# A change to a kernel

A Trainium2 kernel in raw Bass. Each change is traced through the code before it is run; then its result is given, and at the end why.

## The inputs

The reference program's inputs, by name, type and shape:

~~~text
x: float32 [4, 512, 512]
ctx_2048: float32 [4, 1024, 512]
L0_xattn_Wq: float32 [512, 512]
L0_xattn_Wg: float32 [512, 512]
L0_xattn_bg: float32 [512]
L0_xattn_Wkv: float32 [1024, 512]
L0_xattn_Wo: float32 [512, 512]
L0_ffn_Wr: float32 [512, 8]
L0_ffn_We: float32 [8, 512, 512]
L0_ffn_be: float32 [8, 512]
~~~

## The kernel

This version passes the check below. Parts that the changes do not touch are left out, as marked.

~~~python
from contextlib import ExitStack
import concourse.bass as bass
from concourse import mybir
F32 = mybir.dt.float32
F32R = mybir.dt.float32r
BF16 = mybir.dt.bfloat16
U32 = mybir.dt.uint32
I32 = mybir.dt.int32
ALU = mybir.AluOpType
ACT = mybir.ActivationFunctionType
AX_X = mybir.AxisListType.X
P = 128
HEADS = 16
ATTN_EPS = 1e-6
NORM_EPS = 1e-5
def xattn_moe_kernel(nc, x, ctx_in, wq_t, wg_t, bg, wkv_t, wo_t, wr, we, be, out):
    B, L, D = x.shape
    S = ctx_in.shape[1]
    E = we.shape[0]
    KT = D // P
    ST = S // P
    TT = L // P
    G = D // P
    HG = HEADS // G
    HD = D // HEADS
    CW = P + HG
    HC = HD + 1
    assert L == D == 512 and ST == 8 and TT == KT == 4 and E == 8
    GROUP_TILES = ((B - 1) * TT, TT)
    ROWS = [n * P + P for n in GROUP_TILES]
    TILES = [2 * n + E - 1 for n in GROUP_TILES]
    FIRST = [0, TILES[0]]
    M_ALL = sum(TILES)
    NQ = B * TT
    xs_dram = [nc.dram_tensor(f"xs{g}", [E * ROWS[g], D], F32, kind="Internal").ap() for g in range(2)]
    y_dram = [nc.dram_tensor(f"y{g}", [TILES[g] * P, D], F32, kind="Internal").ap() for g in range(2)]
    wx_dram = nc.dram_tensor("we_halves", [E, P, 2 * KT * D], F32, kind="Internal").ap()
    x2_dram = nc.dram_tensor("x2_rows", [B * L, D], F32, kind="Internal").ap()
    out_rows = out.rearrange("b l d -> (b l) d")
    with ExitStack() as stack:
        def sb(name, shape, dt=F32):
            return stack.enter_context(nc.sbuf_tensor(name, shape, dt))
        def sem(name):
            return stack.enter_context(nc.semaphore(name))
        R = sb("R", [P, 2 * E, KT, D], F32R)
        WK, WV, WQ, WG, WO = range(5)
        W_AT = [2, 4, 6, 8, 12]
        def w_hi(n):
            return R[:, W_AT[n], :, :]
        def w_lo(n):
            return R[:, W_AT[n] + 1, :, :]
# ... lines 52 to 61 left out
        x_raw = wraw[:, 1, :, :]
        e_raw = wraw[:, 0, :, :]
        BUF = 4 * D + G * 2 * CW + 2 * D
        buf = sb("buf", [P, BUF])
        ctx_raw = buf[:, 0:4 * D].rearrange("p (s t d) -> p s t d", s=2, t=2)
        vones = buf[:, 4 * D:4 * D + 2 * G * CW].rearrange("p (s g c) -> p s g c", s=2, g=HEADS)
        expk = buf[:, 4 * D + 2 * G * CW:BUF].rearrange("p (s d) -> p s d", s=2)
        expq = expk
        be_all = buf[:, 0:E * D].rearrange("p (e d) -> p e d", e=E)
        khat = sb("khat", [P, 2, D])
        xs_raw = khat
        kvbd = sb("kvbd", [P, G, CW])
        zeros = sb("zeros", [P, D])
        bias = sb("bias", [P, D])
        y_sb = [kvbd[:, :, :].rearrange("p g c -> p (g c)")[:, 0:D], zeros[:, :]]
        num = sb("num", [P, 2, D])
        qhat = sb("qhat", [P, G, L])
        x2T = qhat[:, :, :].rearrange("p t (k c) -> p t k c", k=KT)
        gate = sb("gate", [P, TT, D])
        x2 = gate
        w_raw += [gate[:, :, :], qhat[:, :, :], w_raw[0]]
        normed = sb("normed", [P, 2, D])
        xn = [normed[:, 0, :], normed[:, 1, :], num[:, 0, :], num[:, 1, :]]
        yg = [(qhat[:, 0, :], qhat[:, 1, :]), (qhat[:, 2, :], qhat[:, 3, :]), (xn[0], xn[1]), (xn[2], xn[3])]
        x2r = wraw[:, :, :, :].rearrange("p s t d -> p (s t) d")
        ident = sb("ident", [P, P])
        before = sb("before", [P, P], BF16)
        ones = sb("ones", [P, P], BF16)
        full = [num[:, 0, 0:P], num[:, 0, P:2 * P]]
        mask = sb("mask", [P, CW])
        wr_sb = sb("wr_sb", [P, KT, E])
        iota8 = sb("iota8", [P, E])
        iota_t = sb("iota_t", [P, max(TILES)])
        steps = sb("steps", [P, max(GROUP_TILES)])
        below = sb("below", [P, E, E])
        stats = sb("stats", [P, 6])
        mv = sb("mv", [P, 2, TT, 2])
        rstd = sb("rstd", [P, 2, TT])
        mhalf = sb("mhalf", [P, TT])
        shift = sb("shift", [P, 2, TT])
        den = sb("den", [P, 2, HEADS])
        z = sb("z", [P, 2, HEADS])
        lg = sb("lg", [P, E])
        top = sb("top", [P, E])
        gap = sb("gap", [P, 1])
        egap = sb("egap", [P, 1])
        total = sb("total", [P, 1])
        idx8 = sb("idx8", [P, E], U32)
        idf = sb("idf", [P, TT, E])
        both = sb("both", [P, 2, E])
        members = sb("members", [P, 2, E], BF16)
        w_top = sb("w_top", [P, 2])
        pos = sb("pos", [P, E])
        prod = sb("prod", [P, 2, E])
        rank_t = sb("rank_t", [P, 2])
        run = sb("run", [P, 2, E])
        onehot = sb("onehot", [P, NQ, 2, E])
        rank = sb("rank", [P, NQ, 2])
        wts = sb("wts", [P, NQ, 2])
        yslot = sb("yslot", [P, NQ, 2])
        xidx = sb("xidx", [P, TT, 2], U32)
        gidx = sb("gidx", [P, 4, 2], U32)
        nt = sb("nt", [P, 1 + E])
        tb = sb("tb", [P, E])
        last_t = sb("last_t", [P, 1])
        tile_t = sb("tile_t", [P, max(TILES)])
        tile_e = sb("tile_e", [P, max(TILES)])
        tile_b = sb("tile_b", [P, max(TILES)])
        tile_expert = sb("tile_expert", [P, M_ALL], I32)
        tile_row = sb("tile_row", [P, M_ALL], I32)
        pad_row = sb("pad_row", [P, 2, E], I32)
        tp = [stack.enter_context(nc.psum_tensor(f"tp{i}", [P, KT, P], F32)) for i in range(2)]
        pj = [stack.enter_context(nc.psum_tensor(f"pj{i}", [P, D], F32)) for i in range(4)]
        kvb = [stack.enter_context(nc.psum_tensor(f"kvb{i}", [P, D], F32)) for i in range(2)]
        late_z = [a[:, :].rearrange("p (k c) -> p k c", k=KT) for a in kvb]
        kvp = kvb[0][:, 0:G * HC].rearrange("p (g c) -> p g c", g=G)
        w_loaded = [sem(f"w_loaded{i}") for i in range(2 * 4 + 3)]
        ctx_first = sem("ctx_first")
        small_loaded, x_loaded, be_loaded = sem("small_loaded"), sem("x_loaded"), sem("be_loaded")
        ctx_loaded = [sem(f"ctx_loaded{i}") for i in range(2)]
        x2_stored = sem("x2_stored")
        scattered = [sem(f"scattered{i}") for i in range(TT)]
        padded = [sem(f"padded{g}") for g in range(2)]
        xs_loaded = [sem(f"xs_loaded{i}") for i in range(2)]
        y_stored = [sem(f"y_stored{i}") for i in range(2)]
        gathered = [sem(f"gathered{i}") for i in range(4)]
        x2r_loaded = [sem(f"x2r_loaded{i}") for i in range(2)]
        x2r_late = [sem(f"x2r_late{i}") for i in range(4)]
        out_stored = [sem(f"out_stored{i}") for i in range(4)]
        e_loaded = [sem(f"e_loaded{i}") for i in range(2)]
        wx_loaded = [sem(f"wx_loaded{e}") for e in range(1, E)]
        wx_low, wx_stored = sem("wx_low"), sem("wx_stored")
        consts, zeroed = sem("consts"), sem("zeroed")
        w_high, w_low = sem("w_high"), sem("w_low")
        e_high, we_ready = sem("e_high"), sem("we_ready")
        planned = sem("planned")
        half_combined = sem("half_combined")
        gidx_done, combined = sem("gidx_done"), sem("combined")
        dve_step, pool_step = sem("dve_step"), sem("pool_step")
        dve_passed, pool_passed = sem("dve_passed"), sem("pool_passed")
        PER = {
            "t_c": ST, "h_c": ST, "l_c": ST, "t_x": TT, "h_x": TT, "l_x": TT, "t_a": TT, "h_a": TT, "l_a": TT,
            "t_z": TT, "h_z": TT, "k": ST, "v": ST, "kv": ST, "q": G, "g": TT, "at": TT, "wo": TT,
            "logit": TT, "prefix": TT, "expk": ST, "khat": ST, "v_copied": ST, "kvbd": 1,
            "expq": G, "qhat": G, "biased": TT, "gate": TT, "mean_x": 1, "scale_x": 1, "xn": TT, "ag": TT,
            "x2": TT, "mean_x2": TT, "scale_x2": TT, "x2n": TT, "logit_copied": TT, "gap": TT, "egap": TT, "picked": TT,
            "ranked": TT, "slot": TT,
        }
        SEMS = {name: sem(name) for name in PER}
        def nth(name, b, i):
            return (b + 1) * PER[name] + i + 1
        MOE = {name: sem(name) for name in ("t_m", "h_m", "l_m", "m_done", "y_copied")}
        FIRST_TILE = 0
        def mth(m):
            return m + 3
        KEYS = []
        turn_before = {1: ("z", 0), 2: ("z", 1), 3: ("z", 2), 4: ("z", 3), 6: ("x", 0), 7: ("x", 1)}
        logits = {1: 0, 2: 1, 3: 2, 4: 3}
        prefixes = {2: 0, 3: 1, 4: 2, 5: 3}
        for i in range(ST):
            KEYS += [("T", *turn_before[i])] if i in turn_before else []
            KEYS += [("P", "k", i), ("T", "c", i + 1) if i + 1 < ST else ("T", "x", 2), ("P", "v", i)]
            KEYS += [("L", "", logits[i])] if i in logits else []
            KEYS += [("K", "", prefixes[i])] if i in prefixes else []
            KEYS += [("T", "x", 3)] if i == ST - 1 else []
            KEYS += [("KV", "", i - 1)] if i >= 1 else []
        KEYS += [("KV", "", ST - 1)]
        QUERIES = [("Q", "", g) for g in range(G)]
        QUERIES += [("G", "", 0), ("A", "", 0), ("G", "", 1), ("A", "", 1), ("T", "a", 0), ("G", "", 2), ("A", "", 2),
                    ("T", "a", 1), ("O", "", 0), ("G", "", 3), ("A", "", 3), ("T", "a", 2), ("O", "", 1), ("T", "a", 3),
                    ("O", "", 2), ("T", "c", 0), ("O", "", 3)]
        TP_USES, PJ_USES = [], []
        for step, kind, i in KEYS + QUERIES:
            if step == "T":
                TP_USES.append(("h_z", i, -1) if kind == "z" else ("l_" + kind, i, 0))
            else:
                PJ_USES += {"P": [("expk" if kind == "k" else "v_copied", i, 0)], "L": [("logit_copied", i, -1)],
                            "K": [("ranked", i, -1)], "KV": [], "Q": [("expq", i, 0)], "G": [("biased", i, 0)],
                            "A": [("ag", i, 0)] * 2, "O": [("x2", i, 0)]}[step]
        TP_USES = TP_USES[-1:] + TP_USES[:-1]
        assert TP_USES[0] == ("l_c", 0, 0) and len(TP_USES) % 2 == 0 and len(PJ_USES) % 4 == 0
        def place(uses, name, i, second=0):
            return [use[:2] for use in uses].index((name, i)) + second
        def tp_bank(name, i):
            return tp[place(TP_USES, name, i) % 2]
        def halves(kind, i):
            if kind == "x":
                return xT_hi[:, :, i * P:(i + 1) * P], xT_lo[:, :, i * P:(i + 1) * P]
            hi, lo = (ctxT_hi, ctxT_lo) if kind == "c" else (agT_hi, agT_lo)
            return hi[:, i % 2, :, :], lo[:, i % 2, :, :]
        def pj_bank(name, i, second=0):
            return pj[place(PJ_USES, name, i, second) % 4]
        CHUNKS = {}
        for step, kind, i in KEYS:
            if step in ("L", "K") or kind == "z":
                CHUNKS[step, i] = 2 * KT + len(CHUNKS)
        assert len(CHUNKS) == 3 * KT
        def chunk_loaded(u):
            return w_loaded[u if u < 2 * KT else 2 * KT + u // KT - 2]
        def tiles(m):
            return [("T", "m", m + 1), ("M", "", m)]
        START = tiles(0) + [("T", "z", 0), ("T", "z", 1)] + tiles(1) + [("L", "", 0), ("T", "z", 2)] + tiles(2)
        START += [("L", "", 1), ("T", "z", 3)] + tiles(3) + [("K", "", 0)] + tiles(4) + [("L", "", 2)] + tiles(5)
        START += [("K", "", 1)] + tiles(6) + [("L", "", 3)] + tiles(7) + [("K", "", 2)] + tiles(8) + [("K", "", 3)]
        START += tiles(9) + tiles(10) + tiles(11) + tiles(12)
        LOOP1 = 13
        N_COMB = GROUP_TILES[0]
        LOOP2 = M_ALL - N_COMB
        assert (FIRST[1] - LOOP1) % 2 == 0 and N_COMB == 12 and LOOP2 % 2 == 0 and LOOP2 > FIRST[1]
        def res_tile(c):
            return x2r[:, bass.ds(c, 1), :].rearrange("p a d -> p (a d)")
        block = stack.enter_context(nc.Block())
        @block.sync
        def _(sp):
            srcs = [wkv_t[:, 0:D], wkv_t[:, D:2 * D], wq_t, wg_t, wo_t]
            def load_w_chunks(n):
                for k in range(KT):
                    sp.dma_start(w_raw[n][:, k, :], srcs[n][k * P:(k + 1) * P, :]).then_inc(chunk_loaded(KT * n + k), 16)
            def load_w(n):
                sp.dma_start(w_raw[n], srcs[n].rearrange("(k p) d -> p k d", p=P)).then_inc(chunk_loaded(KT * n), 16)
            def ctx_pair(b, j):
                sp.wait_ge(SEMS["t_c"], nth("t_c", b, 2 * j - 3))
                sp.dma_start(ctx_raw[:, j % 2, :, :],
                             ctx_in[b, 2 * j * P:(2 * j + 2) * P, :].rearrange("(t p) d -> p t d", p=P)).then_inc(ctx_loaded[j % 2], 16)
            def store_x2(b):
                sp.wait_ge(SEMS["x2"], nth("x2", b, TT - 1))
                sp.dma_start(x2_dram[bass.ds(b * L, L), :].rearrange("(t p) d -> p t d", p=P), x2[:, :, :]).then_inc(x2_stored, 16)
            def load_x(b):
                sp.dma_start(x_raw, x[b, :, :].rearrange("(t p) d -> p t d", p=P)).then_inc(x_loaded, 16)
            sp.dma_start(ctx_raw[:, 0, 0, :], ctx_in[0, 0:P, :]).then_inc(ctx_first, 16)
            load_w_chunks(WK)
# ... lines 253 to 258 left out
            load_w(WG)
            sp.wait_ge(w_low, KT)
            load_w(WO)
            sp.wait_ge(w_low, 2 * KT)
            load_x(0)
            ctx_pair(0, 2)
# ... lines 265 to 272 left out
            def load_tile(g, m, slot):
                row = sp.value_load(tile_row[0:1, bass.ds(m, 1)], min_val=0, max_val=E * ROWS[g] - P)
                sp.wait_ge(MOE["t_m"], mth(m - 2))
                sp.dma_start(xs_raw[:, slot, :], xs_dram[g][bass.ds(row, P), :]).then_inc(xs_loaded[slot], 16)
            def pad(g, e, src):
                row = sp.value_load(pad_row[0:1, g, bass.ds(e, 1)], min_val=0, max_val=E * ROWS[g] - P)
                sp.dma_start(xs_dram[g][bass.ds(row, P), :], src).then_inc(padded[g], 16)
            def load_x2r(c, n, loaded):
                sp.dma_start(x2r[:, c % 8:c % 8 + n, :], x2_dram[c * P:(c + n) * P, :].rearrange("(t p) d -> p t d", p=P)).then_inc(loaded, 16)
            def load_halves(e):
                sp.dma_start(R[:, 2 * e:2 * e + 2, :, :].rearrange("p a k d -> p (a k d)").bitcast(F32), wx_dram[e, :, :]).then_inc(wx_loaded[e - 1], 16)
            PAIRS = (FIRST[1] - 3) // 2
# ... lines 285 to 308 left out
            load_halves(6)
            load_tile(0, 4, 0)
            load_halves(7)
            sp.wait_ge(x2_stored, 16 * B)
            sp.wait_ge(SEMS["x2"], nth("x2", B - 1, TT - 1))
            load_x2r(4, 4, x2r_loaded[1])
            with sp.Fori(1, PAIRS - 4) as h:
                load_tile(0, 2 * h + 3, 1)
                load_tile(0, 2 * h + 4, 0)
            sp.wait_ge(planned, 2)
            sp.wait_ge(zeroed, 2)
            for m in range(FIRST[1] - E, FIRST[1]):
                load_tile(0, m, m % 2)
                e = m - (FIRST[1] - E)
                pad(1, e, bias[:, :])
                if e >= 4:
                    load_x2r(e - 4, 1, x2r_loaded[0])
            sp.wait_ge(padded[1], 16 * E)
            for t in range(TT):
                sp.wait_ge(scattered[t], 32 * B)
            for m in range(FIRST[1], LOOP2):
                load_tile(1, m, m % 2)
            with sp.Fori(0, 3) as h:
                for s in range(2):
                    load_tile(1, 2 * h + LOOP2 + s, s)
            for m in range(LOOP2 + 6, M_ALL):
                load_tile(1, m, m % 2)
                c = m - LOOP2 + 2
                if c < N_COMB:
                    sp.wait_ge(out_stored[c % 4], 16)
                    load_x2r(c, 1, x2r_late[c % 4])
        @block.gpsimd
        def _(pool):
            for s in range(2):
                pool.sem_inc(y_stored[s], 16)
            for name in ("scale_x", "scale_x2"):
                pool.sem_inc(SEMS[name], PER[name])
            pool.sem_inc(x2_stored, 16)
            pool.sem_inc(combined, 4)
            n_step = [0, 0, 0]
            def link(ins):
                n_step[0] += 1
                ins.then_inc(pool_step, 1)
                pool.wait_ge(pool_step, n_step[2] * n_step[1] + n_step[0])
            def passed():
                pool.sem_inc(pool_passed, 1)
            nc.gpsimd.memset(zeros[:, :], 0.0).then_inc(zeroed, 1)
            link(nc.gpsimd.memset(ident[:, :], 0.0))
            link(nc.gpsimd.affine_select(out=ident[:, :], in_=ident[:, :], compare_op=ALU.not_equal, fill=1.0,
                                         base=0, pattern=[[-1, P]], channel_multiplier=1))
            link(nc.gpsimd.memset(full[1], 1.0))
            nc.gpsimd.memset(vones[:, :, :, HD:HC], 1.0).then_inc(consts, 1)
            nc.gpsimd.memset(mhalf[:, :], -0.5).then_inc(consts, 1)
            nc.gpsimd.memset(nt[:, 0:1], 0.0).then_inc(consts, 1)
            nc.gpsimd.memset(run[:, :, :], 0.0).then_inc(consts, 1)
            nc.gpsimd.iota(iota8[:, :], pattern=[[1, E]], base=0, channel_multiplier=0,
                           allow_small_or_imprecise_dtypes=True).then_inc(consts, 1)
            nc.gpsimd.iota(iota_t[:, :], pattern=[[1, max(TILES)]], base=0, channel_multiplier=0,
                           allow_small_or_imprecise_dtypes=True).then_inc(consts, 1)
            nc.gpsimd.iota(steps[:, :], pattern=[[P, max(GROUP_TILES)]], base=0, channel_multiplier=0,
                           allow_small_or_imprecise_dtypes=True).then_inc(consts, 1)
            link(nc.gpsimd.memset(mask[:, 0:P], 0.5))
            link(nc.gpsimd.memset(mask[:, P:CW], 1.0))
            m4 = mask[:, 0:P].rearrange("p (h e) -> p h e", h=HG)
            for ap, pat in ((m4, [[-HD, HG], [0, HD]]), (mask[:, P:CW], [[-HD, HG]])):
                link(nc.gpsimd.affine_select(out=ap, in_=ap, compare_op=ALU.is_ge, fill=0.0, base=0,
                                             pattern=pat, channel_multiplier=1))
                link(nc.gpsimd.affine_select(out=ap, in_=ap, compare_op=ALU.is_ge, fill=0.0, base=HD - 1,
                                             pattern=[[-s, c] for s, c in pat], channel_multiplier=-1))
            link(nc.gpsimd.memset(full[0], 0.0))
            link(nc.gpsimd.affine_select(out=full[0], in_=full[0], compare_op=ALU.is_ge, fill=1.0,
                                         base=0, pattern=[[-1, P]], channel_multiplier=1))
            link(nc.gpsimd.memset(below[:, :, :], 0.0))
            link(nc.gpsimd.affine_select(out=below[:, :, :], in_=below[:, :, :], compare_op=ALU.is_ge, fill=1.0,
                                         base=0, pattern=[[-1, E], [1, E]], channel_multiplier=0))
            nc.gpsimd.tensor_copy(before[:, :], full[0]).then_inc(consts, 1)
            nc.gpsimd.tensor_copy(ones[:, :], full[1]).then_inc(consts, 1)
            def scatter(g, b, t):
                pool.wait_ge(SEMS["slot"], nth("slot", b, t))
                passed()
                for j in range(2):
                    nc.gpsimd.indirect_dma_start(out=xs_dram[g][:, :], out_offset=bass.IndirectOffsetOnAxis(ap=xidx[:, t, j:j + 1], axis=0),
                                                 in_=xn[t], in_offset=None).then_inc(scattered[t], 16)
            def scale(k, t0, n, name, b, i):
                pool.wait_ge(SEMS["mean" + name], nth("mean" + name, b, i))
                passed()
                link(nc.gpsimd.tensor_tensor(rstd[:, k, t0:t0 + n], rstd[:, k, t0:t0 + n], mhalf[:, 0:n], ALU.pow))
                nc.gpsimd.tensor_tensor(shift[:, k, t0:t0 + n], shift[:, k, t0:t0 + n], rstd[:, k, t0:t0 + n],
                                        ALU.mult).then_inc(SEMS["scale" + name], 1)
            def load_expert(e, h):
                pool.dma_start(e_raw[:, 2 * h:2 * h + 2, :],
                               we[e, h * 2 * P:(h + 1) * 2 * P, :].rearrange("(k p) f -> p k f", p=P)).then_inc(e_loaded[h], 16)
            def load_expert_at(e, h):
                pool.dma_start(e_raw[:, 2 * h:2 * h + 2, :],
                               we[bass.ds(e, 1), h * 2 * P:(h + 1) * 2 * P, :].rearrange("a (k p) f -> p (a k) f", p=P)).then_inc(e_loaded[h], 16)
            def cut_first(h):
                ks = slice(2 * h, 2 * h + 2)
                pool.wait_ge(e_loaded[h], 16)
                nc.gpsimd.tensor_copy(R[:, 0, ks, :], e_raw[:, ks, :]).then_inc(e_high, 1)
                pool.wait_ge(e_high, h + 1)
                nc.gpsimd.tensor_tensor(R[:, 1, ks, :], e_raw[:, ks, :], R[:, 0, ks, :].bitcast(F32),
                                        ALU.subtract).then_inc(we_ready, 1)
                pool.wait_ge(we_ready, h + 1)
            def cut_to_dram(e, h):
                ks = slice(2 * h, 2 * h + 2)
                u = 2 * e - 2 + h
                pool.wait_ge(e_loaded[h], 16 * e + 16)
                pool.wait_ge(wx_stored, 16 * u)
                passed()
                nc.gpsimd.tensor_copy(aux[:, 0:2, :], e_raw[:, ks, :]).then_inc(e_high, 1)
                pool.wait_ge(e_high, 2 * e + h + 1)
                nc.gpsimd.tensor_tensor(aux[:, 2:4, :], e_raw[:, ks, :], aux[:, 0:2, :].bitcast(F32),
                                        ALU.subtract).then_inc(wx_low, 1)
                pool.wait_ge(wx_low, u + 1)
                passed()
                pool.dma_start(wx_dram[bass.ds(e, 1), :, :].rearrange("x p (a k d) -> p (x a) k d", a=2, k=KT)[:, :, ks, :],
                               aux[:, :, :].rearrange("p (a k) d -> p a k d", a=2).bitcast(F32)).then_inc(wx_stored, 16)
            scale(0, 0, TT, "_x", 0, 0)
            pool.wait_ge(w_low, 5 * KT)
            load_expert(0, 0)
            load_expert(0, 1)
            cut_first(0)
            load_expert(1, 0)
            cut_first(1)
            load_expert(1, 1)
            cut_to_dram(1, 0)
            cut_to_dram(1, 1)
            start, per = n_step[0], TT + 1
            with pool.Fori(0, B - 1) as b:
                n_step[1:] = [per, b]
                load_expert_at(2 * b + 2, 0)
                load_expert_at(2 * b + 2, 1)
                cut_to_dram(2 * b + 2, 0)
                load_expert_at(2 * b + 3, 0)
                cut_to_dram(2 * b + 2, 1)
                load_expert_at(2 * b + 3, 1)
                for t in range(TT):
                    scale(1, t, 1, "_x2", b, t)
                cut_to_dram(2 * b + 3, 0)
                scatter(0, b, 0)
                scatter(0, b, 1)
                scale(0, 0, TT, "_x", b + 1, 0)
                scatter(0, b, 2)
                scatter(0, b, 3)
                cut_to_dram(2 * b + 3, 1)
                assert n_step[0] == start + per
            n_step[:] = [start + per * (B - 1), 0, 0]
            last = B - 1
            def halves_in(e):
                pool.wait_ge(wx_loaded[e - 1], 16)
                pool.sem_inc(we_ready, 2)
            halves_in(1)
            for t in range(TT):
                scale(1, t, 1, "_x2", last, t)
            halves_in(2)
            halves_in(3)
            halves_in(4)
            pool.wait_ge(SEMS["wo"], nth("wo", last, TT - 1))
            nc.gpsimd.memset(bias[:, :], 0.0).then_inc(zeroed, 1)
            halves_in(5)
            halves_in(6)
            halves_in(7)
            for t in range(TT):
                scatter(1, last, t)
            def gather(g, c, slot):
                pool.wait_ge(gidx_done, c + 1)
                pool.wait_ge(combined, c + 1)
                passed()
                for j in range(2):
                    nc.gpsimd.indirect_dma_start(out=yg[slot][j], out_offset=None, in_=y_dram[g][:, :],
                                                 in_offset=bass.IndirectOffsetOnAxis(ap=gidx[:, slot, j:j + 1], axis=0)).then_inc(gathered[slot], 16)
            def y_ready(g):
                n = FIRST[g] + TILES[g]
                pool.wait_ge(y_stored[0], 16 + 16 * ((n + 1) // 2))
                pool.wait_ge(y_stored[1], 16 + 16 * (n // 2))
            for t in range(TT):
                pool.wait_ge(scattered[t], 32 * B)
            y_ready(0)
            with pool.Fori(0, N_COMB // 4) as h:
                for s in range(4):
                    gather(0, 4 * h + s, s)
            y_ready(1)
            for c in range(N_COMB, NQ):
                gather(1, c, c % 4)
        @block.scalar
        def _(act):
            for name in ("h_c", "h_x", "h_a", "h_z", "expk", "v_copied", "expq", "gate", "xn", "x2n", "egap"):
                act.sem_inc(SEMS[name], PER[name])
            act.sem_inc(MOE["h_m"], 2)
            def high_w(u):
                act.wait_ge(chunk_loaded(u), 16)
                nc.scalar.copy(w_hi(u // KT)[:, u % KT, :], w_raw[u // KT][:, u % KT, :]).then_inc(w_high, 1)
            def high(kind, b, i, src=None):
                if kind == "c":
                    act.wait_ge(SEMS["v"], nth("v", b, i - 2))
                if kind == "a":
                    act.wait_ge(SEMS["wo"], nth("wo", b, i - 2))
                dst = x2T[:, i, :, :] if kind == "z" else halves(kind, i)[0]
                act.wait_ge(SEMS["t_" + kind], nth("t_" + kind, b, i))
                src = src if src is not None else tp_bank("h_z" if kind == "z" else "l_" + kind, i)[:, :, :]
                nc.scalar.copy(dst, src).then_inc(SEMS["h_" + kind], 1)
            LAST = B - 1
            def exp_gap(b, t):
                act.wait_ge(SEMS["gap"], nth("gap", b, t))
                nc.scalar.activation(egap[:, :], gap[:, :], ACT.Exp).then_inc(SEMS["egap"], 1)
            def norm(k, t, name, b, src):
                nc.scalar.activation(xn[t], src, ACT.Identity, bias=shift[:, k, t:t + 1], scale=rstd[:, k, t:t + 1]).then_inc(SEMS[name], 1)
            def norm_x(b, t, before_):
                act.wait_ge(SEMS["scale_x"], nth("scale_x", b, 0))
                if before_ is not None:
                    act.wait_ge(scattered[t], 32 * before_ + 32)
                    act.wait_ge(SEMS["t_z"], nth("t_z", before_, t))
                norm(0, t, "xn", b, x_raw[:, t, :])
            def norm_x2(b, t):
                act.wait_ge(SEMS["scale_x2"], nth("scale_x2", b, t))
                if t >= 2:
                    act.wait_ge(SEMS["t_a"], nth("t_a", b, t))
                norm(1, t, "x2n", b, x2[:, t, :])
            def keys(b, before_):
                for step, kind, i in KEYS:
                    if before_ is None and (step, i) in CHUNKS and kind in ("", "z"):
                        high_w(CHUNKS[step, i])
                    elif step == "T":
                        high(kind, b if kind != "z" else before_, i)
                    elif step == "P" and kind == "k":
                        act.wait_ge(SEMS["k"], nth("k", b, i))
                        act.wait_ge(SEMS["kv"], nth("kv", b, i - 2))
                        nc.scalar.activation(khat[:, i % 2, :], pj_bank("expk", i)[:, :], ACT.Relu)
                        act.wait_ge(SEMS["khat"], nth("khat", b, i - 2)) if i >= 2 else act.wait_ge(SEMS["qhat"], nth("qhat", b, i - 2))
                        nc.scalar.activation(expk[:, i % 2, :], pj_bank("expk", i)[:, :], ACT.Exp).then_inc(SEMS["expk"], 1)
                    elif step == "P":
                        act.wait_ge(SEMS["v"], nth("v", b, i))
                        act.wait_ge(SEMS["kv"], nth("kv", b, i - 2))
                        nc.scalar.copy(vones[:, i % 2, :, 0:HD], pj_bank("v_copied", i)[:, :].rearrange("p (g c) -> p g c", g=HEADS)).then_inc(SEMS["v_copied"], 1)
                        if i == 0 and before_ is not None:
                            norm_x2(before_, TT - 1)
                        if i in (4, 5):
                            norm_x(b, i - 4, before_)
                        if i == 6:
                            norm_x(b, 2, before_)
                            norm_x(b, 3, before_)
                    elif step == "L":
                        exp_gap(before_, i)
            def queries(b):
                for step, kind, i in QUERIES:
                    if step == "T" and kind == "c":
                        if b is LAST:
                            high_m(0, 0)
                        else:
                            high("c", b + 1, 0)
                    elif step == "T":
                        high(kind, b, i)
                    elif step == "Q":
                        act.wait_ge(SEMS["q"], nth("q", b, i))
                        nc.scalar.activation(qhat[:, i, :], pj_bank("expq", i)[:, :], ACT.Relu)
                        act.wait_ge(SEMS["qhat"], nth("qhat", b, i - 2)) if i >= 2 else act.wait_ge(SEMS["khat"], nth("khat", b, ST + i - 2))
                        nc.scalar.activation(expq[:, i % 2, :], pj_bank("expq", i)[:, :], ACT.Exp).then_inc(SEMS["expq"], 1)
                    elif step == "G":
                        act.wait_ge(SEMS["biased"], nth("biased", b, i))
                        nc.scalar.activation(gate[:, i, :], gate[:, i, :], ACT.Tanh, scale=0.5).then_inc(SEMS["gate"], 1)
                    elif step == "O" and i >= 1:
                        norm_x2(b, i - 1)
            def high_m(m, slot):
                act.wait_ge(MOE["t_m"], mth(m))
                if m is FIRST_TILE:
                    act.wait_ge(wx_stored, 16 * 2 * (E - 1))
                act.wait_ge(MOE["m_done"], mth(m - 2))
                nc.scalar.copy(xsT_hi[:, slot, :, :], tp[slot][:, :, :]).then_inc(MOE["h_m"], 1)
            act.wait_ge(zeroed, 1)
            nc.scalar.activation(egap[:, :], zeros[:, 0:1], ACT.Exp)
            high_w(0)
            high("c", 0, 0)
            for u in range(1, 2 * KT):
                high_w(u)
            keys(0, None)
            with act.Fori(0, B - 1) as b:
                queries(b)
                keys(b + 1, b)
            queries(B - 1)
            def store_y(g, m, slot):
                act.wait_ge(MOE["y_copied"], mth(m))
                act.dma_start(y_dram[g][bass.ds((m - FIRST[g]) * P, P), :], y_sb[slot]).then_inc(y_stored[slot], 16)
            def store_out(c, slot, res):
                act.wait_ge(combined, c + 5)
                act.dma_start(out_rows[bass.ds(c * P, P), :], res).then_inc(out_stored[slot], 16)
            for step, kind, i in START:
                if step == "T" and kind == "m":
                    high_m(i, i % 2)
                elif step == "T":
                    high("z", LAST, i, late_z[i % 2])
                    if i == 0:
                        norm_x2(LAST, TT - 1)
                elif step == "M":
                    if i >= 1:
                        store_y(0, i - 1, (i - 1) % 2)
                elif step == "L":
                    exp_gap(LAST, i)
            with act.Fori(0, (FIRST[1] - LOOP1) // 2) as h:
                for s in range(2):
                    high_m(2 * h + LOOP1 + s + 1, (LOOP1 + s + 1) % 2)
                    store_y(0, 2 * h + LOOP1 + s - 1, (LOOP1 + s - 1) % 2)
            for m in range(FIRST[1], LOOP2 + 1):
                high_m(m + 1, (m + 1) % 2)
                store_y(0 if m == FIRST[1] else 1, m - 1, (m - 1) % 2)
            with act.Fori(0, N_COMB // 4 - 1) as h:
                for s in range(4):
                    high_m(4 * h + LOOP2 + s + 2, s % 2)
                    store_y(1, 4 * h + LOOP2 + s, s % 2)
# ... lines 617 to 628 left out
        def _(dve):
            for name in ("l_c", "l_x", "l_a", "khat", "kvbd", "qhat", "biased", "mean_x", "ag", "x2", "mean_x2",
                         "logit_copied", "ranked", "gap", "picked", "slot"):
                dve.sem_inc(SEMS[name], PER[name])
            for name in ("l_m", "y_copied"):
                dve.sem_inc(MOE[name], 2)
            n_step = [0, 0, 0]
            def link(ins):
                n_step[0] += 1
                ins.then_inc(dve_step, 1)
                dve.wait_ge(dve_step, n_step[2] * n_step[1] + n_step[0])
            def passed():
                dve.sem_inc(dve_passed, 1)
            def low_w(u):
                dve.wait_ge(w_high, u + 1)
                nc.vector.tensor_tensor(w_lo(u // KT)[:, u % KT, :], w_raw[u // KT][:, u % KT, :], w_hi(u // KT)[:, u % KT, :].bitcast(F32),
                                        ALU.subtract).then_inc(w_low, 1)
            LAST = B - 1
            def low(kind, b, i):
                hi, lo = halves(kind, i)
                dve.wait_ge(SEMS["h_" + kind], nth("h_" + kind, b, i))
                nc.vector.tensor_tensor(lo, tp_bank("l_" + kind, i)[:, :, :], hi.bitcast(F32), ALU.subtract).then_inc(SEMS["l_" + kind], 1)
            def low_m(m, slot):
                dve.wait_ge(MOE["h_m"], mth(m))
                nc.vector.tensor_tensor(xsT_lo[:, slot, :, :], tp[slot][:, :, :], xsT_hi[:, slot, :, :].bitcast(F32), ALU.subtract).then_inc(MOE["l_m"], 1)
            def stats_x(b, t):
                if t == 0:
                    dve.wait_ge(x_loaded, b * 16 + 16)
                link(nc.vector.bn_stats(stats[:, :], x_raw[:, t, :]))
                passed()
                agg = nc.vector.bn_aggr(mv[:, 0, t, :], stats[:, :])
                link(agg)
                if t == TT - 1:
                    centre(0, 0, TT, "mean_x")
            def centre(k, t0, n, name):
                nc.vector.tensor_scalar(shift[:, k, t0:t0 + n], mv[:, k, t0:t0 + n, 0], -1.0, None, ALU.mult)
                nc.vector.tensor_scalar(rstd[:, k, t0:t0 + n], mv[:, k, t0:t0 + n, 1], NORM_EPS, None, ALU.add).then_inc(SEMS[name], 1)
            def pick_two(b, t, bank):
# ... lines 667 to 671 left out
                link(nc.vector.max(top[:, :], lg[:, :]))
                nc.vector.tensor_tensor(gap[:, :], top[:, 1:2], top[:, 0:1], ALU.subtract).then_inc(SEMS["gap"], 1)
                link(nc.vector.max_index(idx8[:, :], top[:, :], lg[:, :]))
                link(nc.vector.tensor_copy(idf[:, t, :], idx8[:, :]))
# ... lines 676 to 684 left out
            def rank_two(g, b, t, bank):
                q = bass.ds(b * TT + t, 1)
                dve.wait_ge(SEMS["prefix"], nth("prefix", b, t))
                link(nc.vector.tensor_tensor(pos[:, :], bank[:, 0:E], run[:, g, :], ALU.add))
                nc.vector.tensor_tensor(run[:, g, :], bank[:, E:2 * E], run[:, g, :], ALU.add).then_inc(SEMS["ranked"], 1)
                dve.wait_ge(SEMS["ranked"], nth("ranked", b, t))
                link(nc.vector.tensor_tensor(prod[:, :, :], onehot[:, q, :, :].rearrange("p a j e -> p (a j) e"),
                                             pos[:, :].rearrange("p (a e) -> p a e", a=1).broadcast_to((P, 2, E)), ALU.mult))
                link(nc.vector.tensor_reduce(rank_t[:, :], prod[:, :, :], AX_X, ALU.add))
                link(nc.vector.tensor_scalar(rank[:, q, :].rearrange("p a j -> p (a j)"), rank_t[:, :], 1.0, None, ALU.mult))
                nc.vector.scalar_tensor_tensor(xidx[:, t, :], idf[:, t, 0:2], float(ROWS[g]), rank_t[:, :], ALU.mult, ALU.add).then_inc(SEMS["slot"], 1)
                dve.wait_ge(SEMS["slot"], nth("slot", b, t))
# ... lines 697 to 720 left out
            def attend(b, t):
# ... lines 722 to 729 left out
                for h in range(2):
                    zz = z[:, t % 2, 8 * h:8 * h + 8].rearrange("p (g c a) -> p g c a", g=2, a=1)
                    last = nc.vector.tensor_tensor(
                        num[:, t % 2, 2 * h * P:(2 * h + 2) * P].rearrange("p (g c e) -> p g c e", g=2, e=HD),
                        banks[h][:, :, 0:P].rearrange("p g (c e) -> p g c e", e=HD), zz.broadcast_to((P, 2, HG, HD)), ALU.mult)
                link(last)
                dve.wait_ge(SEMS["gate"], nth("gate", b, t))
                nc.vector.scalar_tensor_tensor(num[:, t % 2, :], gate[:, t, :], 1.0, num[:, t % 2, :], ALU.add, ALU.mult).then_inc(SEMS["ag"], 1)
            def residual(b, t):
                dve.wait_ge(SEMS["wo"], nth("wo", b, t))
                nc.vector.tensor_tensor(x2[:, t, :], pj_bank("x2", t)[:, :], x_raw[:, t, :], ALU.add).then_inc(SEMS["x2"], 1)
                dve.wait_ge(SEMS["x2"], nth("x2", b, t))
                link(nc.vector.bn_stats(stats[:, :], x2[:, t, :]))
                passed()
                link(nc.vector.bn_aggr(mv[:, 1, t, :], stats[:, :]))
                centre(1, t, 1, "mean_x2")
# ... lines 746 to 769 left out
            def index(c, slot):
                nc.vector.tensor_scalar(gidx[:, slot, :], yslot[:, bass.ds(c, 1), :].rearrange("p a j -> p (a j)"), 1.0, None, ALU.mult).then_inc(gidx_done, 1)
            def plan(g, tmp):
                T, N, q0 = TILES[g], GROUP_TILES[g], g * GROUP_TILES[0]
                big = tmp[:, 0:T * E].rearrange("p (t e) -> p t e", t=T)
                def over(ap, n):
                    return ap.rearrange("p (a e) -> p a e", a=1).broadcast_to((P, n, E))
                def each(ap, n):
                    return ap.rearrange("p (a e) -> p a e", e=1).broadcast_to((P, ap.shape[1], n))
# ... lines 779 to 786 left out
                link(nc.vector.tensor_tensor(last_t[:, :], tb[:, E - 1:E], nt[:, E:E + 1], ALU.add))
                link(nc.vector.tensor_scalar(last_t[:, :], last_t[:, :], 1.0, None, ALU.subtract))
                yield
                link(nc.vector.tensor_scalar(tile_t[:, 0:T], iota_t[:, 0:T], last_t[:, 0:1], None, ALU.min))
                link(nc.vector.tensor_tensor(big, each(tile_t[:, 0:T], E), over(tb[:, :], T), ALU.is_ge))
                link(nc.vector.tensor_reduce(tile_e[:, 0:T], big, AX_X, ALU.add))
                link(nc.vector.tensor_scalar(tile_e[:, 0:T], tile_e[:, 0:T], 1.0, None, ALU.subtract))
                link(nc.vector.tensor_tensor(big, big, over(nt[:, 0:E], T), ALU.mult))
                link(nc.vector.tensor_reduce(tile_b[:, 0:T], big, AX_X, ALU.add))
                link(nc.vector.tensor_tensor(tile_t[:, 0:T], tile_t[:, 0:T], tile_b[:, 0:T], ALU.subtract))
                nc.vector.tensor_copy(tile_expert[:, FIRST[g]:FIRST[g] + T], tile_e[:, 0:T])
                link(nc.vector.tensor_scalar(tile_b[:, 0:T], tile_e[:, 0:T], float(ROWS[g]), None, ALU.mult))
# ... lines 799 to 810 left out
            dve.wait_ge(small_loaded, 32)
            dve.wait_ge(consts, 9)
            keys(0, None)
            start, per = n_step[0], 2 * TT + 2 * TT + 8 * TT + 4 * TT + 3 * TT
# ... lines 815 to 823 left out
            def copy_y(m, slot, n):
                e = dve.value_load(tile_expert[0:1, bass.ds(m, 1)], min_val=0, max_val=E - 1)
                dve.wait_ge(MOE["m_done"], mth(m))
                dve.wait_ge(y_stored[slot], 16 * n + 16)
                nc.vector.tensor_tensor(y_sb[slot], pj[slot][:, :], be_all[:, bass.ds(e, 1), :].rearrange("p a d -> p (a d)"), ALU.add).then_inc(MOE["y_copied"], 1)
            def combine(c, slot, n, res, following=True):
                w = [wts[:, bass.ds(c, 1), j:j + 1].rearrange("p a j -> p (a j)") for j in range(2)]
                dve.wait_ge(gathered[slot], 32 * n + 32)
                nc.vector.scalar_tensor_tensor(res, yg[slot][0], w[0], res, ALU.mult, ALU.add).then_inc(half_combined, 1)
                if following:
                    index(c + 4, slot)
                dve.wait_ge(half_combined, c + 1)
                nc.vector.scalar_tensor_tensor(res, yg[slot][1], w[1], res, ALU.mult, ALU.add).then_inc(combined, 1)
# ... lines 837 to 876 left out
        def _(pe):
            for name in ("t_c", "t_x", "t_a", "t_z", "k", "v", "kv", "q", "g", "at", "wo", "logit", "prefix"):
                pe.sem_inc(SEMS[name], PER[name])
            for name in ("t_m", "m_done"):
                pe.sem_inc(MOE[name], 2)
            pe.wait_ge(pool_step, 2)
            LAST = B - 1
            def free(uses, banks, b, name, i, second=0):
                n = place(uses, name, i, second)
                b = b - uses[n][2]
                was, j, off = uses[n - len(banks)]
                pe.wait_ge(SEMS[was], nth(was, (b if n >= len(banks) else b - 1) + off, j))
                return banks[n % len(banks)]
            def turn(kind, b, i, src, bank=None):
                if bank is None:
                    bank = free(TP_USES, tp, b, "h_z" if kind == "z" else "l_" + kind, i)
                for k in range(KT):
                    last = nc.tensor.transpose(bank[:, k, :], src[:, k * P:(k + 1) * P], ident[:, :])
                last.then_inc(SEMS["t_" + kind], 1)
            def three(bank, s_hi, s_lo, m_hi, m_lo, chunk0=None):
                for k in range(KT):
                    if chunk0 is not None:
                        pe.wait_ge(w_low, chunk0 + k + 1)
                    nc.tensor.matmul(bank[:, :], s_hi(k), m_hi(k), start=(k == 0), stop=False)
                    nc.tensor.matmul(bank[:, :], s_hi(k), m_lo(k), start=False, stop=False)
                    last = nc.tensor.matmul(bank[:, :], s_lo(k), m_hi(k), start=False, stop=(k == KT - 1))
                return last
            def logits_of(b, t, bank):
                pe.wait_ge(SEMS["h_z"], nth("h_z", b, t))
                for k in range(KT):
                    for c in range(0, P, HD):
                        last = nc.tensor.matmul(bank[c:c + HD, 0:E], x2T[:, t, k, c:c + HD], wr_sb[:, k, :], start=(k == 0), stop=(k == KT - 1),
                                                skip_group_check=True, tile_position=(0, c))
                last.then_inc(SEMS["logit"], 1)
            def prefix_of(b, t, bank):
                pe.wait_ge(SEMS["picked"], nth("picked", b, t))
                for e0, counted in ((0, before), (E, ones)):
                    for c in range(0, P, HD):
                        last = nc.tensor.matmul(bank[c:c + HD, e0:e0 + E], counted[:, c:c + HD], members[:, t % 2, :], start=True, stop=True,
                                                skip_group_check=True, tile_position=(0, c))
                last.then_inc(SEMS["prefix"], 1)
            def turn_c(b, i):
                pe.wait_ge(ctx_loaded[(i // 2) % 2], b * 32 + 16 * (i // 4 + 1))
                turn("c", b, i, ctx_raw[:, (i // 2) % 2, i % 2, :])
            def keys(b, before_):
                for step, kind, i in KEYS:
# ... lines 923 to 944 left out
                    elif step == "KV":
                        if before_ is None and i == 0:
                            pe.wait_ge(consts, 9)
                        pe.wait_ge(SEMS["khat"], nth("khat", b, i))
                        pe.wait_ge(SEMS["v_copied"], nth("v_copied", b, i))
# ... lines 950 to 956 left out
            def turn_m(m, slot, n):
                pe.wait_ge(xs_loaded[slot], 16 * n + 16)
                pe.wait_ge(MOE["l_m"], mth(m - 2))
                for k in range(KT):
                    last = nc.tensor.transpose(tp[slot][:, k, :], xs_raw[:, slot, k * P:(k + 1) * P], ident[:, :])
                last.then_inc(MOE["t_m"], 1)
            def queries(b):
                for step, kind, i in QUERIES:
# ... lines 965 to 988 left out
                    elif step == "T":
                        pe.wait_ge(SEMS["ag"], nth("ag", b, i))
                        turn("a", b, i, num[:, i % 2, :])
                    elif step == "O":
                        pe.wait_ge(SEMS["l_a"], nth("l_a", b, i))
# ... lines 994 to 997 left out
            keys(0, None)
            pe.wait_ge(w_low, 5 * KT)
            for b in range(B - 1):
                queries(b)
                keys(b + 1, b)
            queries(B - 1)
            def expert(m, slot):
                e = pe.value_load(tile_expert[0:1, bass.ds(m, 1)], min_val=0, max_val=E - 1)
                pe.wait_ge(we_ready, 2 * e + 2)
                pe.wait_ge(MOE["l_m"], mth(m))
                pe.wait_ge(MOE["y_copied"], mth(m - 2))
                def part(block_of, k):
                    return R[:, bass.ds(block_of, 1), k, :].rearrange("p a d -> p (a d)")
                three(pj[slot], lambda k: xsT_hi[:, slot, k, :], lambda k: xsT_lo[:, slot, k, :],
                      lambda k: part(2 * e, k), lambda k: part(2 * e + 1, k)).then_inc(MOE["m_done"], 1)
# ... lines 1013 to 1046 left out
_INS = ["x", "ctx_2048", "L0_xattn_Wq", "L0_xattn_Wg", "L0_xattn_bg", "L0_xattn_Wkv", "L0_xattn_Wo",
        "L0_ffn_Wr", "L0_ffn_We", "L0_ffn_be"]
_TURNED = {"L0_xattn_Wq", "L0_xattn_Wg", "L0_xattn_Wkv", "L0_xattn_Wo"}
_OUTS = [((4, 512, 512), "float32")]
def kernel(**inputs):
# ... lines 1052 to 1057 left out
    for name in _INS:
        a = _np.ascontiguousarray(_np.asarray(inputs[name]).T if name in _TURNED else inputs[name])
        arrays[f"in_{name}_dram"] = a
        args.append(nc.dram_tensor(f"in_{name}_dram", a.shape, _mybir.dt.from_np(a.dtype), kind="ExternalInput").ap())
    for i, (shape, dtype) in enumerate(_OUTS):
        dt = _mybir.dt.from_np(_np.dtype(dtype))
        args.append(nc.dram_tensor(f"out_{i}_dram", shape, dt, kind="ExternalOutput").ap())
# ... lines 1065 to 1069 left out
~~~

## The check

Each version is built for the chip and then run in the instruction-level simulator with its race detector on. The run must end, and the outputs must be finite and agree with the reference within bounds. A version can fail by a data race, a semaphore race, a deadlock, NaN or inf, wrong values, a read of memory that it has not written, or a refusal by the build. The simulator fills memory that was never written with NaN and refuses most reads of bytes that still belong to an earlier tile.

## Change 1, to the kernel above

~~~diff
--- before.py
+++ after.py
@@ -154,6 +154,8 @@
         consts, zeroed = sem("consts"), sem("zeroed")
         w_high, w_low = sem("w_high"), sem("w_low")
         e_high, we_ready = sem("e_high"), sem("we_ready")
+        first_loaded = [sem(f"first_loaded{k}") for k in range(KT)]
+        first_high, first_low = sem("first_high"), sem("first_low")
         planned = sem("planned")
         half_combined = sem("half_combined")
         gidx_done, combined = sem("gidx_done"), sem("combined")
@@ -401,35 +403,41 @@
             def load_expert_at(e, h):
                 pool.dma_start(e_raw[:, 2 * h:2 * h + 2, :],
                                we[bass.ds(e, 1), h * 2 * P:(h + 1) * 2 * P, :].rearrange("a (k p) f -> p (a k) f", p=P)).then_inc(e_loaded[h], 16)
-            def cut_first(h):
-                ks = slice(2 * h, 2 * h + 2)
-                pool.wait_ge(e_loaded[h], 16)
-                nc.gpsimd.tensor_copy(R[:, 0, ks, :], e_raw[:, ks, :]).then_inc(e_high, 1)
-                pool.wait_ge(e_high, h + 1)
-                nc.gpsimd.tensor_tensor(R[:, 1, ks, :], e_raw[:, ks, :], R[:, 0, ks, :].bitcast(F32),
-                                        ALU.subtract).then_inc(we_ready, 1)
-                pool.wait_ge(we_ready, h + 1)
+            def load_first(k):
+                pool.dma_start(num[:, k % 2, 0:D], we[0, k * P:(k + 1) * P, :]).then_inc(first_loaded[k], 16)
+            def cut_first(k):
+                pool.wait_ge(first_loaded[k], 16)
+                nc.gpsimd.tensor_copy(R[:, 0, k, :], num[:, k % 2, 0:D]).then_inc(first_high, 1)
+                pool.wait_ge(first_high, k + 1)
+                nc.gpsimd.tensor_tensor(R[:, 1, k, :], num[:, k % 2, 0:D], R[:, 0, k, :].bitcast(F32),
+                                        ALU.subtract).then_inc(first_low, 1)
+                pool.wait_ge(first_low, k + 1)
             def cut_to_dram(e, h):
                 ks = slice(2 * h, 2 * h + 2)
                 u = 2 * e - 2 + h
-                pool.wait_ge(e_loaded[h], 16 * e + 16)
+                pool.wait_ge(e_loaded[h], 16 * e)
                 pool.wait_ge(wx_stored, 16 * u)
                 passed()
                 nc.gpsimd.tensor_copy(aux[:, 0:2, :], e_raw[:, ks, :]).then_inc(e_high, 1)
-                pool.wait_ge(e_high, 2 * e + h + 1)
+                pool.wait_ge(e_high, 2 * e + h - 1)
                 nc.gpsimd.tensor_tensor(aux[:, 2:4, :], e_raw[:, ks, :], aux[:, 0:2, :].bitcast(F32),
                                         ALU.subtract).then_inc(wx_low, 1)
                 pool.wait_ge(wx_low, u + 1)
                 passed()
                 pool.dma_start(wx_dram[bass.ds(e, 1), :, :].rearrange("x p (a k d) -> p (x a) k d", a=2, k=KT)[:, :, ks, :],
                                aux[:, :, :].rearrange("p (a k) d -> p a k d", a=2).bitcast(F32)).then_inc(wx_stored, 16)
+            pool.wait_ge(w_low, 2 * KT)
+            pool.wait_ge(consts, 9)
+            load_first(0)
+            load_first(1)
+            for k in range(KT):
+                cut_first(k)
+                if k + 2 < KT:
+                    load_first(k + 2)
+            pool.sem_inc(we_ready, 2)
             scale(0, 0, TT, "_x", 0, 0)
             pool.wait_ge(w_low, 5 * KT)
-            load_expert(0, 0)
-            load_expert(0, 1)
-            cut_first(0)
             load_expert(1, 0)
-            cut_first(1)
             load_expert(1, 1)
             cut_to_dram(1, 0)
             cut_to_dram(1, 1)
@@ -518,6 +526,8 @@
                 if before_ is not None:
                     act.wait_ge(scattered[t], 32 * before_ + 32)
                     act.wait_ge(SEMS["t_z"], nth("t_z", before_, t))
+                elif t >= 2:
+                    act.wait_ge(first_low, KT)
                 norm(0, t, "xn", b, x_raw[:, t, :])
             def norm_x2(b, t):
                 act.wait_ge(SEMS["scale_x2"], nth("scale_x2", b, t))
~~~

### Trace

1. The diff, hunk by hunk.
 - Hunk 1 adds six semaphores: `first_loaded[0..3]`, `first_high`, `first_low`.
 - Hunk 2 replaces half-wise `cut_first(h)` (source `e_raw`, semaphores `e_loaded`, `e_high`, `we_ready`) with `load_first(k)` and `cut_first(k)`, which stage `we[0]` in `num[:, k % 2, 0:D]` and write `R[:, 0, k, :]` and `R[:, 1, k, :]`.
 - In `cut_to_dram` the `e_loaded` wait becomes `16 * e`, and the `e_high` wait becomes `2 * e + h - 1`.
 - The expert-0 block moves ahead of `scale(0, 0, TT, "_x", 0, 0)`, behind `w_low >= 2 * KT` and `consts >= 9`, and ends in `pool.sem_inc(we_ready, 2)`. The `load_expert(0, ...)` calls go.
 - Hunk 3 adds `act.wait_ge(first_low, KT)` in `norm_x` for `before_` None and `t >= 2`.

2. Semaphore supply. Listed groups outside `PER` and `MOE` come to 67, `PER` has 42 names and `MOE` 5, so 114 before and 120 after. The Trainium skill's overview gives the 256 on the core, of which some are reserved, and the six fit.

3. Shapes and operands. `num` is `[P, 2, D]` F32, and one slot is `[P, 512]`. `we[0, k*P:(k+1)*P, :]` is `[128, 512]`, and the rows match block k of the old `(k p) f -> p k f` layout. `R[:, 0, k, :]` is `[P, 512]` F32R, the slice that `part(0, k)` reads. The DMA is F32 to F32 from the Pool queue with no cast. All operands are in SBUF, so GpSimd may touch them.

4. Do the constants in `num` clash with the staging? `full[0]` and `full[1]` are `num[:, 0, 0:P]` and `num[:, 0, P:2*P]`. Their memsets and `affine_select` are in `link`, and their readers are the copies to `before` and `ones`. The `consts` increments are vones, mhalf, nt, run, iota8, iota_t, steps (7), then before and ones: 9. A value of 9 needs all of them, so `pool.wait_ge(consts, 9)` orders both reads before `load_first(0)`. Slot 1 has no earlier printed user.

5. Staging reuse by hand. `load_first(0)` goes to slot 0 and `load_first(1)` to slot 1.
 - k=0: wait `first_loaded[0] >= 16`, copy gives `first_high` 1, wait 1, subtract gives `first_low` 1, wait 1, then `load_first(2)` writes slot 0. Both reads of slot 0 are finished: the copy through `first_high`, the subtract through `first_low`.
 - k=1: the same with counts 2, then `load_first(3)` into slot 1.
 - k=2 and k=3: slots 0 and 1, counts 3 and 4, no further load.
 Each load has its own semaphore, so no increments from two DMAs mix. Full 16 means all data landed, as the Trainium skill's DMA page states.

6. Could ACT write `num` during the staging? `xn[2]` and `xn[3]` are `num[:, 0, :]` and `num[:, 1, :]`. In `keys(0, None)`, `norm_x(0, 2, None)` and `norm_x(0, 3, None)` run at i == 6, with `before_` None and t >= 2, so they wait `first_low >= 4`, after the last subtract. `norm_x(0, 0)` and `norm_x(0, 1)` write `normed`, which is untouched. `norm_x2` with t >= 2 comes only in `queries` or later, on the same queue after that wait.

7. Could DVE write `num` first? `attend(0, 0)` writes `num[:, 0, ...]` from attention banks. Part of `attend` is left out. Its products come from PE `A` steps, which follow `Q` over all four x tiles, including tiles 2 and 3 made from `xn[2]` and `xn[3]`. ACT made those after `first_low >= 4`, so the data chain puts `attend` after the staging. Use of `num` as `plan`'s `tmp` is unseen, but planning uses routing counts from x2, which come later still.

8. Are `R` blocks 0 and 1 free at `w_low >= 8`? `W_AT` is 2, 4, 6, 8, 12, each with its neighbour, so weights occupy 2 to 9 and 12, 13. The lines placing `xT_hi`, `ctxT_hi`, `agT_hi`, `xsT_hi` and `aux` are left out. The old code filled blocks 0 and 1 during the first batch and nothing printed refills them, while the x, ctx and ag halves are rewritten every batch, so those cannot lie there. A buffer dead by `w_low >= 20` is the remaining candidate. `w_raw` has five entries: gate, qhat and `w_raw[0]` for the last three. The load of x into `wraw[:, 1]` behind `w_low >= 8`, and of `e_raw` behind `w_low >= 20`, show the first two to be the `wraw` halves. No early tenant of block 0 or 1 is left.

9. Deadlock by the earlier waits? `w_low >= 8` needs chunks 0 to 7: SP loads them, ACT does `high_w(0)` to `high_w(7)` before `keys(0, None)`, and DVE subtracts. ACT needs `zeroed`, and PE needs `pool_step >= 2`; Pool gives both before its new waits. PE's ctx tile 0 needs no `scale_x`. ACT first needs `scale_x` at i == 4. Pool reaches `scale` after four loads and eight instructions that depend on none of ACT's norms. `first_low` 4 is reached before `scale`, so the ACT wait at i == 6 always ends.

10. `e_loaded` counts. Expert 0 no longer increments. Expert 1 gives 16 and the wait is `16 * 1`. In the loop b=0: expert 2 gives 32 with wait 32, and expert 3 gives 48 with wait 48. Last trip b=2: experts 6 and 7 give 96 and 112, with waits 96 and 112. Each half keeps its own semaphore, and the next load of a half is issued after the previous cut's `wx_low` wait.

11. `e_high` counts. The cuts run in order u = 2e - 2 + h, and the wait is u + 1 = 2e + h - 1. (1,0) waits 1, (1,1) waits 2, (2,0) waits 3, (7,1) waits 14. The old offset of two was expert 0's pair, now in `first_high`. No other printed wait uses `e_high`.

12. `load_expert(1, 0)` and `load_expert(1, 1)` write `wraw[:, 0]`. The removed `cut_first` read those bytes, and now the WO cut is the last to read them before. `pool.wait_ge(w_low, 5 * KT)` stays directly above them. DVE's subtract runs after `w_high`, so ACT's read is covered too.

13. `we_ready`. Pool has waited `first_low >= 4`, and each copy through `first_high`, before its `sem_inc` of 2. All eight writes have landed, so PE's `2 * e + 2` = 2 for expert 0 is sound. `halves_in(1)` to `halves_in(7)` take the count to 16, matching e = 7. The increments come from one queue in one order.

14. `link` counts. The new block calls neither `link` nor `passed`, so `n_step` and `assert n_step[0] == start + per` keep their values. The removed block held neither.

15. Forecast. No fault follows from the steps. The riskiest new access is the staging of `we[0]` in `num`, which ACT overwrites as `xn[2]` and `xn[3]`; `act.wait_ge(first_low, KT)` closes it, with `consts >= 9` on the other side. What uncertainty remains lies in the unseen placement lines. The version should pass.

Verdict before the run: it passes the check (chance of passing: 90 in 100).

### Result

The version passed the check. It also gave the right result on a Trainium2 chip.

## Why change 1 passed

A near version failed with a data race:

~~~text
RaceCondition: Single-core race (core 0)
WRITE(num) without proper synchronization with prior op READ(num) which is Pool instruction #28, but this WRITE is only synchronized with Pool instructions through #26. The current op is SDMA packets on SWDGE queue 0 (qPoolDynamic) engines 0,1,2,3,4,5,6,7,8,9,10,11,12,13,14,15 (#0 on engine 0).
Prior Instruction I-808 :  PL TensorCopy out=[dt.bfloat16@ones_set:[[128, 128], [1, 128]]] in=[dt.float32@num_set+128:[[1024, 128], [1, 128]]]  update:S[consts]++1
[cut]
~~~

From that version to this one:

~~~diff
--- before.py
+++ after.py
@@ -428,4 +428,5 @@
                                aux[:, :, :].rearrange("p (a k) d -> p a k d", a=2).bitcast(F32)).then_inc(wx_stored, 16)
             pool.wait_ge(w_low, 2 * KT)
+            pool.wait_ge(consts, 9)
             load_first(0)
             load_first(1)
~~~

The easiest break is `load_first(0)`, which overwrites `num[:, 0, 0:D]`. The constants `full[0]` and `full[1]` live there, and the last readers are the Pool copies to `before` and `ones`, each ending in `.then_inc(consts, 1)` with no `link`. `pool.wait_ge(consts, 9)` orders both copies before the DMA: 7 earlier increments plus these 2.

The near version lacks exactly that line. Its message names the SWDGE write to `num` against the Pool TensorCopy that reads `num_set+128` into `ones_set`, with synchronisation reaching only instruction #26 of the needed #28. Pool issue order does not order a DMA after an unfinished Pool read; that rule rests on the message and on the code's own waits.

In the old kernel the first printed writers of `num` after Pool's own constants were ACT's norms, behind `scale_x`, which needs DVE's `mean_x`. The DVE calls that produce it are left out; if they lie in `keys(0, None)`, they come after `dve.wait_ge(consts, 9)`, so no Pool wait was needed.

On the other side, `act.wait_ge(first_low, KT)` holds `xn[2]` and `xn[3]`, which alias `num`, until the fourth subtract has finished. A version without that wait was not run. Slot reuse is closed by `first_high` and `first_low` before each later load.

The trace in hindsight. The forecast was right. Step 4 decided it: it named the unlinked readers of `full[0]` and `full[1]` and recounted `consts` to 9. Steps 5 and 6 close the reuse of the slots and ACT's alias. Step 7 rests on left-out lines of `attend` and `plan`; step 8 infers the tenants of `R` from unseen placements; step 9 takes DVE's order of the weight cuts from left-out lines. The pass settles those doubts for the simulator's run, and the correct chip result agrees with it.

To carry over. When a DMA is newly staged into a scratch buffer early in a kernel, list that buffer's earlier tenants under every alias, and check that the issuing queue waits for the completion of their last reads, including reads by its own engine.
